# A change to a kernel

A Trainium2 kernel in raw Bass. Each change is traced through the code before it is run; then its result is given, and at the end why.

## The inputs

From the reference program:

~~~python
kernel_name = 'mk_seq_postln_d1_jaxref_r8_b83ff8'
~~~

The reference program's inputs, by name, type and shape:

~~~text
L0_attn_x: float32 [16, 256, 128]
L0_attn_Wq: float32 [128, 128]
L0_attn_bq: float32 [128]
L0_attn_Wk: float32 [128, 128]
L0_attn_bk: float32 [128]
L0_attn_Wv: float32 [128, 128]
L0_attn_bv: float32 [128]
L0_attn_Wo: float32 [128, 128]
L0_attn_bo: float32 [128]
L0_attn_head_mask: float32 [16]
L0_ffn_Wfc_s: float32 [128, 512]
L0_ffn_bfc_s: float32 [512]
L0_ffn_Wproj_s: float32 [512, 128]
L0_ffn_bproj_s: float32 [128]
L0_ffn_Wr: float32 [128, 8]
L0_ffn_Wfc: float32 [8, 128, 512]
L0_ffn_bfc: float32 [8, 512]
L0_ffn_Wproj: float32 [8, 512, 128]
L0_ffn_bproj: float32 [8, 128]
~~~

## The kernel

This version passes the check below. Parts that the changes do not touch are left out, as marked.

~~~python
from contextlib import ExitStack
import concourse.bass as bass
from concourse import mybir
F32 = mybir.dt.float32
BF16 = mybir.dt.bfloat16
F16 = mybir.dt.float16
ACT = mybir.ActivationFunctionType
ALU = mybir.AluOpType
AX_X = mybir.AxisListType.X
P = 128
D = 128
HEADS = 16
DH = D // HEADS
BATCHES = 16
SEQ = 256
TOKENS = BATCHES * SEQ
TILES = SEQ // P
HALF = HEADS // 2
PAIRS = HEADS // 2
QUADS = HEADS // 4
EPS = 1e-5
SCORE_SCALE = float(DH) ** -0.5
TERMS = 3
BAND = 32
BANDS = P // BAND
IN_BAND = HEADS // BANDS
# ... lines 27 to 36 stand in the diff
class Batch:
    def __init__(self, n):
        self.n = n
        self.par = n % 2
        self.half = n // 2
    def exists(self):
        return 0 <= self.n < BATCHES
def ring_order():
    at = {("q", 0): 0, ("k", 0): 1}
    for t in range(STEPS):
        for p in range(PAIRS):
            if Batch(t - 2).exists():
                at["pair", t - 2, p] = len(at)
            if p == Q_AT and Batch(t + 1).exists():
                at["q", t + 1] = len(at)
            if p == K_AT and Batch(t + 1).exists():
                at["k", t + 1] = len(at)
            if p == TURN_AT and turned_in(t) is not None:
                at["turned", turned_in(t)] = len(at)
            if p == LOGIT_AT and turned_in(t) is not None:
                at["logits", turned_in(t)] = len(at)
            if p == LOGIT_AT and t in COUNT_STEPS:
                at["counts", COUNT_STEPS[t]] = len(at)
    return at
def turned_in(t):
    g = (t - 6) // 2
    return g if t % 2 == 0 and 0 <= g < TURNED_EARLY else None
def halved_in(t):
    return turned_in(t + 1)
def run_steps(step):
    for t in range(STEPS):
        step(t)
def build_attention(nc, a):
    ctx = ExitStack()
    with ctx:
        def sb(name, shape, dt=F32):
            return ctx.enter_context(nc.sbuf_tensor(name, shape, dt))
        def ps(name, shape, dt=F32):
            return ctx.enter_context(nc.psum_tensor(name, shape, dt))
        def sem(name):
            return ctx.enter_context(nc.semaphore(name))
        qk_rows = nc.dram_tensor("qk_rows", [2, 2 * TERMS, DH, HEADS, SEQ], F16, kind="Internal").ap()
        wq = sb("wq", [D, D])
        wk = sb("wk", [D, D])
        wv = sb("wv", [D, D])
        wo = sb("wo", [D, D])
        wo_masked = sb("wo_masked", [D, D])
        bq = sb("bq", [D, 1])
        bk = sb("bk", [D, 1])
        bv = sb("bv", [D, 1])
        mask_col = sb("mask_col", [D, 1])
        bo_row = sb("bo_row", [P, D])
        bv_masked = sb("bv_masked", [D, P])
        out_bias = sb("out_bias", [P, D])
        ident = sb("ident", [P, P])
        ident16 = sb("ident16", [P, P], F16)
        minus_half = sb("minus_half", [P, TILES])
        warm = sb("warm", [P, TILES])
        blank = sb("blank", [P, 2 * SEQ], F16)
        x_t = sb("x_t", [D, 3, SEQ])
        x_in = sb("x_in", [P, 2, TILES, D])
        xb = sb("xb", [P, TILES, D])
        z = sb("z", [P, TILES, D])
        qk = sb("qk", [D, 2, SEQ])
        qk_parts = sb("qk_parts", [D, 2, 2, 2, SEQ], F16)
        qk_stack = sb("qk_stack", [P, 2, 2, IN_BAND, SEQ], F16)
        q_stack, k_stack = qk_stack[:, :, 0], qk_stack[:, :, 1]
        v_aug = sb("v_aug", [P, 2, TILES, HEADS, 32])
        row_max = sb("row_max", [P, HEADS, TILES])
        max_scaled = sb("max_scaled", [P, 2, HALF * TILES])
        max_parts = sb("max_parts", [P, 2, MAX_PARTS, HALF * TILES], F16)
        max_t = sb("max_t", [MAX_PARTS * HALF * TILES, 2, P], F16)
        probs = sb("probs", [P, PROBS, 2, TILES, SEQ])
        av = sb("av", [P, 2, SEQ])
        sum_inv = sb("sum_inv", [P, 2 * HEADS])
        heads_out = sb("heads_out", [P, TILES, D])
        heads_t = sb("heads_t", [D, SEQ])
        stats = sb("stats", [P, TILES, 6])
        mean_var = sb("mean_var", [P, TILES, 2])
        var_eps = sb("var_eps", [P, TILES])
# ... lines 117 to 127 left out
        place = ring_order()
        def ring(key):
            return ring_ps[:, place[key] % 2]
        def ring16(key):
            return ring(key)[:, 0].rearrange("p t q -> p (t q)").bitcast(F16)
        def filled(key):
            return place[key] + 1
# ... lines 135 to 237 left out
        def _(pool):
# ... lines 239 to 303 left out
            def step(t):
# ... lines 305 to 311 left out
                placer.send(PLACED.get(t, (0, 0))[0])
# ... lines 313 to 320 left out
                placer.send(PLACED.get(t, (0, 0))[1])
            run_steps(step)
        @block.scalar
        def _(act):
# ... lines 325 to 383 left out
            def step(t):
# ... lines 385 to 416 left out
                if t in COUNT_STEPS:
                    share_gap(nc, act, a, COUNT_STEPS[t])
# ... lines 419 to 424 left out
                if t in COUNT_STEPS:
                    take_counts(COUNT_STEPS[t])
                if late.exists():
                    exp_pair(late, 7)
            act.wait_ge(consts_made, 2)
            nc.scalar.activation(warm[:], minus_half[:], ACT.Exp).then_inc(warmed, 1)
            act.wait_ge(qk_weights_in, 64)
            evacuate("q", Batch(0), bq)
            evacuate("k", Batch(0), bk)
            run_steps(step)
        @block.vector
        def _(dve):
            nc.vector.memset(blank[:], 0.0).then_inc(blank_made, 1)
            nc.vector.memset(k_stack, MAX_UNIT).then_inc(k_cleared, 1)
            nc.vector.memset(v_aug[:], 0.0).then_inc(bv_made, 1)
            dve.wait_ge(bv_made, 1)
            for s in range(2):
                nc.vector.memset(v_aug[:, :, :, s * HALF:(s + 1) * HALF, 16 * s + DH:16 * s + DH + 1], 1.0).then_inc(bv_made, 1)
            dve.wait_ge(weights_in, 64)
            nc.vector.tensor_tensor(bv_masked[:], bv[:].to_broadcast([D, P]), mask_col[:].to_broadcast([D, P]), ALU.mult)\
              .then_inc(bv_made, 1)
            nc.vector.tensor_tensor(wo_masked[:], wo[:], mask_col[:].to_broadcast([D, D]), ALU.mult).then_inc(bv_made, 1)
            dve.wait_ge(bias_ps, 1)
            dve.wait_ge(bcast_in, 16)
            nc.vector.tensor_tensor(out_bias[:], bias_sum, bo_row[:], ALU.add).then_inc(bias_made, 1)
            def largest(b, h):
                dve.wait_ge(scores_ready, HEADS * b.n + h + 1)
                if h % HALF == 0 and b.n >= 1:
                    dve.wait_ge(max_split, (2 * b.n + h // HALF - 1) * 3)
                nc.vector.tensor_reduce(row_max[:, h], s1_ps[:, h % 2], AX_X, ALU.max, negate=True).then_inc(max_done, 1)
            blocks = misc_ps[:].rearrange("p (n r) -> p n r", r=16)
            def invert_sums(b):
                dve.wait_ge(av_turned, b.n + 1)
                if b.n >= 1:
                    dve.wait_ge(heads_turned, b.n)
                nc.vector.reciprocal(sum_inv[:].unsqueeze(2), blocks[:, :, DH:DH + 1]).then_inc(normalised, 1)
            def normalise(b):
                dve.wait_ge(normalised, 2 * b.n + 1)
                nc.vector.tensor_tensor(heads_out[:].rearrange("p t (h d) -> p (t h) d", d=DH), blocks[:, :, 0:DH],
                                        sum_inv[:].unsqueeze(2).to_broadcast([P, 2 * HEADS, DH]), ALU.mult)\
                  .then_inc(normalised, 1)
            def add_residual(b):
                dve.wait_ge(y_ready, b.n + 1)
                if b.n >= 1:
                    dve.wait_ge(x1_made, 2 * b.n)
                dve.wait_ge(xb_made, b.n + 1)
                nc.vector.tensor_tensor(z[:], half_ps.rearrange("p (t d) -> p t d", d=D), xb[:], ALU.add).then_inc(z_made, 1)
            def take_stats(b):
                dve.wait_ge(z_made, b.n + 1)
                for t in range(TILES):
                    nc.vector.bn_stats(stats[:, t], z[:, t]).then_inc(stats_done, 1)
            def take_mean(b):
                dve.wait_ge(stats_done, 4 * b.n + 2)
                if b.n >= 1:
                    dve.wait_ge(x1_made, 2 * b.n)
                for t in range(TILES):
                    nc.vector.bn_aggr(mean_var[:, t], stats[:, t]).then_inc(stats_done, 1)
            router = Router(nc, dve, a)
            def logits_taken(c):
                dve.wait_ge(ring_emptied, emptied(("logits", SHARES[c][1] // GROUP - 1)))
            def counts_taken(c):
                dve.wait_ge(ring_emptied, emptied(("counts", c)))
            def halve(g):
                dve.wait_ge(x1_made, 4 * g + 4)
                cut_rows(nc, dve, a, g)
            def step(t):
                now, last, gone = Batch(t - 1), Batch(t - 3), Batch(t - 4)
                if now.exists():
                    largest(now, 0)
                    largest(now, 1)
                if gone.exists():
                    add_residual(gone)
                if now.exists():
                    largest(now, 2)
                if gone.exists():
                    take_stats(gone)
                if now.exists():
                    largest(now, 3)
                if gone.exists():
                    take_mean(gone)
                if t == 3:
                    router.split()
# ... lines 507 to 513 stand in the diff
                    for h in range(4, 8):
# ... lines 515 to 521 stand in the diff
                    invert_sums(last)
                    normalise(last)
                if now.exists():
                    for h in range(8, 12):
# ... lines 526 to 532 stand in the diff
                    halve(halved_in(t))
# ... lines 534 to 546 stand in the diff
            def make_bias_sum():
                pe.wait_ge(bv_made, 5)
                pe.wait_ge(weights_in, 64)
                nc.tensor.matmul(bias_sum, bv_masked[:], wo[:], start=True, stop=True).then_inc(bias_ps, 1)
                pe.wait_ge(consts_made, 4)
            begun = [0]
            def begin(key):
                assert place[key] == begun[0]
                if begun[0] >= 2:
                    pe.wait_ge(ring_emptied, begun[0] - 1)
                begun[0] += 1
            def keep_clock(times):
                if begun[0] >= 2:
                    pe.wait_ge(ring_emptied, begun[0] - 1)
                for _ in range(times):
                    nc.tensor.matmul(ring_ps[:, begun[0] % 2, 1].rearrange("p t q -> p (t q)"), blank[:, 0:P], blank[:],
                                     start=True, stop=True)
            def band_of(stack, b, h, rows):
                lo = h // IN_BAND * BAND
                return stack[lo:lo + rows, b.par, h % IN_BAND]
            def wait_for_scores(b, h):
                if h % HALF == 0:
                    pe.wait_ge(stacks_in[b.par][h // HALF], 32 * (b.half + 1))
                if b.n >= 1 or h >= 2:
                    pe.wait_ge(max_done, HEADS * b.n + h - 1)
            def scores(b, h, t):
                mm = nc.tensor.matmul(s1_ps[:, h % 2, t], band_of(q_stack, b, h, TERM_ROWS)[:, t * P:(t + 1) * P],
                                      band_of(k_stack, b, h, TERM_ROWS), start=True, stop=True)
                if t == TILES - 1:
                    mm.then_inc(scores_ready, 1)
            def wait_for_shifted(b, n):
                p = n // 2
                if b.n == 0 and n == 0:
                    keep_clock(14)
                if n % HALF == 0:
                    pe.wait_ge(max_in[n // HALF], 32 * (b.n + 1))
                if n % 2 == 0:
                    begin(("pair", b.n, p))
            def shifted_scores(b, n, t):
                p, h, rows = n // 2, n ^ 4, TERM_ROWS + MAX_PARTS
                mm = nc.tensor.matmul(ring(("pair", b.n, p))[:, n % 2, t], band_of(k_stack, b, h, rows)[:, t * P:(t + 1) * P],
                                      band_of(q_stack, b, h, rows), start=True, stop=True)
                if n % 2 and t == TILES - 1:
                    mm.then_inc(ring_filled, 1)
            def quad(b, n):
                g = n ^ 1
                r, s = g // 2, g % 2
                pe.wait_ge(ring_emptied, emptied(("pair", b.n, 2 * n + 1)))
                if n == 0:
                    pe.wait_ge(v_evacuated, 2 * b.n + 2)
                    if b.n >= 1:
                        pe.wait_ge(av_evacuated, b.n)
                    else:
                        pe.wait_ge(bias_made, 1)
                for t in range(TILES):
                    for j in range(4):
                        mm = nc.tensor.matmul(av_ps[32 * j:32 * j + 32, r], v_aug[:, b.par, t, s * HALF + r * 4 + j],
                                              probs[:, (PAIRS * b.n + 2 * n + j // 2) % PROBS, j % 2, t], start=(s == 1 and t == 0),
                                              stop=(s == 0 and t == 1))
                mm.then_inc(quad_done, 1)
            def turn_max(b, half):
                pe.wait_ge(max_split, (2 * b.n + half) * 3 + 3)
                nc.tensor.transpose(turned_max, max_parts[:, half].rearrange("p r n -> p (r n)"), ident16[:])\
                  .then_inc(max_turned, 1)
            def project(which, b, w):
                key = (which, b.n)
                begin(key)
                if which == "q":
                    pe.wait_ge(xt_in[b.n % 3], 16 * (b.n // 3 + 1))
                nc.tensor.matmul(ring(key)[:, 0, 0], w[:], x_t[:, b.n % 3], start=True, stop=True).then_inc(ring_filled, 1)
            def project_v(b):
                for t in range(TILES):
                    mm = nc.tensor.matmul(half_ps[:, t * D:(t + 1) * D], x_t[:, b.n % 3, t * P:(t + 1) * P], wv[:],
                                          start=True, stop=True)
                mm.then_inc(v_projected, 1)
            def turn_av(b):
                pe.wait_ge(av_evacuated, b.n + 1)
                for t in range(TILES):
                    for r in range(2):
                        mm = nc.tensor.transpose(misc_ps[:, (t * 2 + r) * P:(t * 2 + r + 1) * P],
# ... lines 627 to 652 left out
            def step(t):
                ahead, new, now, late, last, gone = (Batch(t - back) for back in range(-1, 5))
                for p in range(PAIRS):
# ... lines 656 to 683 left out
                                pe.wait_ge(max_evacuated, 2 * late.n + 1)
                            turn_max(late, 1)
                    if p == 2 and now.exists():
                        if now.n == 0:
                            pe.wait_ge(weights_in, 64)
                        if late.exists():
                            pe.wait_ge(max_evacuated, 2 * late.n + 2)
                        project_v(now)
                        if not last.exists():
                            keep_clock(2)
                    if p == TURN_AT and turned_in(t) is not None:
                        turn(turned_in(t))
                    if p == 3:
                        if ahead.exists():
                            project("k", ahead, wk)
                        if not now.exists() and last.exists():
                            keep_clock(4)
                        if last.exists():
                            if now.exists():
                                pe.wait_ge(v_evacuated, 2 * now.n + 2)
                            elif late.exists():
                                pe.wait_ge(max_evacuated, 2 * late.n + 2)
                            else:
                                pe.wait_ge(z_made, gone.n + 1)
                            turn_av(last)
                        elif now.exists():
                            keep_clock(2)
                    if p == 4 and late.exists():
                        quad(late, 0)
                    elif p == 4 and now.exists():
                        keep_clock(3)
                    if p == 5:
                        if late.exists():
                            quad(late, 1)
                        elif now.exists():
                            keep_clock(3)
                        if now.exists():
                            if last.exists():
                                pe.wait_ge(normalised, 2 * last.n + 2)
                            else:
                                pe.wait_ge(v_evacuated, 2 * now.n + 2)
                            turn_max(now, 0)
                    if p == 6:
                        if last.exists():
                            if now.exists():
                                pe.wait_ge(max_evacuated, 2 * now.n + 1)
                            if not now.exists():
                                keep_clock(4)
                            turn_heads(last)
                        elif now.exists():
                            keep_clock(2)
                    if p == LOGIT_AT and turned_in(t) is not None:
                        find_logits(turned_in(t))
                    if p == LOGIT_AT and t in COUNT_STEPS:
                        count(COUNT_STEPS[t])
                    if p == 7:
                        if late.exists():
                            quad(late, 2)
                        elif now.exists():
                            keep_clock(3)
            pe.wait_ge(qk_weights_in, 64)
            project("q", Batch(0), wq)
            project("k", Batch(0), wk)
            make_bias_sum()
            pe.wait_ge(blank_made, 1)
            keep_clock(20)
            run_steps(step)
I32 = mybir.dt.int32
U32 = mybir.dt.uint32
EXPERTS = 8
SHARED = EXPERTS
ALL = EXPERTS + 1
HIDDEN = 512
CHUNKS = HIDDEN // P
FC, PROJ = 0, HIDDEN
BOTH = HIDDEN + CHUNKS * D
TOP = 2
TOKEN_TILES = TOKENS // P
GROUP = 4
GROUPS = TOKEN_TILES // GROUP
# ... lines 764 to 770 stand in the diff
ROW = D + 2
ROW16 = 2 * ROW
TABLE_LEN = -(-(SLOT_BLOCKS + 4) // 4) * 4
STAGES = 3
FIRST_CAST, FIRST_SPLIT = 3, 4
GATE, DEST = D, D + 1
NOWHERE = 1 << 20
X_UNIT = 64.0
W_UNIT = 2048.0
UNIT = X_UNIT * W_UNIT
ROUTING_CONSTS = 22
COUNTS = EXPERTS * max(hi - lo for lo, hi in SHARES)
MOST_BLOCKS = TOKENS // BLOCK
FAR_BELOW = -3.0e38
class Tile:
    def __init__(self, u, c, back, count):
        self.n = u * 4 + (c - back)
        self.buf = (c - back) % 4
        self.count = count
        self.fixed = isinstance(u, int)
    def exists(self):
        return not self.fixed or 0 <= self.n < self.count
    def since(self, n):
        return not self.fixed or self.n >= n
def run_tiles(step, steps):
    for s in range(steps):
        step(s // 4, s % 4)
def make_moe_buffers(nc, a, ctx):
    def sb(name, shape, dt=F32):
        return ctx.enter_context(nc.sbuf_tensor(name, shape, dt))
    a["x1_all"] = sb("x1_all", [P, TOKEN_TILES, D])
    a["rows1"] = sb("rows1", [P, TOKEN_TILES, ROW])
    a["rows2"] = sb("rows2", [P, TOKEN_TILES, ROW])
    a["w16"] = sb("w16", [P, 2, ALL, BOTH], F16)
    a["b16"] = sb("b16", [P, ALL + 1, P], F16)
    a["b_units_in"] = sb("b_units", [P, ALL, CHUNKS])
    a["wr16"] = sb("wr16", [D, 2, EXPERTS], F16)
    a["pick"] = sb("pick", [P, CHUNKS, P], F16)
    a["ident_h"] = sb("ident_h", [P, P], F16)
    a["before"] = sb("before", [P, P], BF16)
    a["ones16"] = sb("ones16", [P, P], BF16)
    a["counting"] = sb("counting", [P, TABLE_LEN], I32)
    a["number"] = sb("number", [P, TABLE_LEN])
    a["from_end"] = sb("from_end", [P, EXPERTS])
    a["block_start"] = sb("block_start", [P, MOST_BLOCKS])
    a["ones8"] = sb("ones8", [P, EXPERTS])
    a["not_first"] = [sb(f"not_first{c}", [P, EXPERTS, hi - lo]) for c, (lo, hi) in enumerate(SHARES)]
    a["w_router"] = sb("w_router", [D, EXPERTS])
    a["logits"] = sb("logits", [P, TOKEN_TILES, EXPERTS])
    a["hot"] = sb("hot", [P, TOP, TOKEN_TILES, EXPERTS])
    a["chosen"] = sb("chosen", [P, TOKEN_TILES, EXPERTS], BF16)
    a["gap"] = sb("gap", [P, TOKEN_TILES])
    a["exp_gap"] = sb("exp_gap", [P, TOKEN_TILES])
    a["in_tile"] = sb("in_tile", [P, COUNTS])
    a["ahead_of"] = sb("ahead_of", [P, COUNTS])
    a["slot_at"] = sb("slot_at", [P, TOP, TOKEN_TILES], U32)
    a["passing"] = sb("passing", [P, len(SHARES), EXPERTS])
    for name, width in (("taken", EXPERTS), ("blocks", EXPERTS), ("shift", EXPERTS), ("end", EXPERTS), ("free", 1)):
        a[name] = sb(name, [P, len(SHARES) + 1, width])
    most = max(hi - lo for lo, hi in SHARES)
    a["rest"] = sb("rest", [P, most, EXPERTS])
    a["best"] = sb("best", [P, TOP, most])
    a["score"] = sb("score", [P, most, EXPERTS])
    a["first"] = sb("first", [P, most])
    a["gate1"] = sb("gate1", [P, most])
    a["up_to"] = sb("up_to", [P, COUNTS])
    a["base2"] = sb("base2", [P, COUNTS])
    a["rank"] = sb("rank", [P, most, EXPERTS])
    a["over"] = sb("over", [P, most, EXPERTS])
    a["full"] = sb("full", [P, EXPERTS, MOST_BLOCKS])
    for name in ("extra", "fresh", "delta", "base", "some", "more"):
        a[name] = sb(name, [P, EXPERTS])
    for name in ("gap_made", "gap_exp", "chosen_made", "counts_copied", "slots_known", "routed", "router_split",
                 "weights_high", "weights_low", "biases_in", "units_in", "state_made"):
        a[name] = ctx.enter_context(nc.semaphore(name))
    a["weights_in"] = [ctx.enter_context(nc.semaphore(f"weights_in_{k}")) for k in range(STAGES)]
    a["rows_copied"] = [ctx.enter_context(nc.semaphore(f"rows_copied{c}")) for c in range(len(SHARES))]
    a["router_in"] = ctx.enter_context(nc.semaphore("router_in"))
    a["routing_consts"] = ctx.enter_context(nc.semaphore("routing_consts"))
    a["empty_row"] = sb("empty_row", [P, ROW])
    a["slots"] = nc.dram_tensor("slots", [SLOT_TILES * P, ROW], F32, kind="Internal").ap()
    a["results"] = nc.dram_tensor("results", [TOP * TOKENS, D], F32, kind="Internal").ap()
    a["empty_made"] = ctx.enter_context(nc.semaphore("empty_made"))
    a["x16"] = sb("x16", [D, TOKEN_TILES, 2, P], F16)
    for name in ("x_high", "x_low"):
        a[name] = ctx.enter_context(nc.semaphore(name))
    a["rows_placed"] = ctx.enter_context(nc.semaphore("rows_placed"))
    a["slots_emptied"] = [ctx.enter_context(nc.semaphore(f"slots_emptied{k}")) for k in range(2)]
def load_for_moe(sp, a, w_stage, b32, t):
    if t == 0:
        sp.dma_start(a["w_router"][:], a["w_r"]).then_inc(a["router_in"], 16)
    if t == 1:
        sp.dma_start(a["b_units_in"][:], a["b_units"]).then_inc(a["units_in"], 16)
        sp.wait_ge(a["routing_consts"], 2)
        for row in (0, 32):
            sp.dma_start(b32[row:row + CHUNKS, ALL], a["b_fc_shared"].rearrange("(c m) -> c m", m=P)).then_inc(a["biases_in"], 16)
            sp.dma_start(b32[row:row + 1, 0:ALL], a["b_proj"].unsqueeze(0)).then_inc(a["biases_in"], 16)
    e = t - FIRST_LOADED
    if 0 <= e < ALL:
        if e >= STAGES:
            sp.wait_ge(a["weights_low"], 2 * (e - STAGES + 2))
        sp.dma_start(w_stage[:, e % STAGES, FC:FC + HIDDEN], a["w_fc"][:, e]).then_inc(a["weights_in"][e % STAGES], 16)
        sp.dma_start(w_stage[:, e % STAGES, PROJ:BOTH], a["w_proj"][:, e]).then_inc(a["weights_in"][e % STAGES], 16)
    lo = (t - FIRST_EMPTIED) * EMPTY_TILES
    if 0 <= lo < SLOT_TILES:
        if lo == 0:
            sp.wait_ge(a["empty_made"], 2)
        hi = min(SLOT_TILES, lo + EMPTY_TILES)
        sp.dma_start(a["slots"][lo * P:hi * P].rearrange("(s p) r -> p s r", p=P),
                     a["empty_row"][:].unsqueeze(1).to_broadcast([P, hi - lo, ROW]))\
          .then_inc(a["slots_emptied"][int(lo >= FIRST_TILES)], 16)
def copy_rows(sp, a, g):
    tiles = slice(g * GROUP, (g + 1) * GROUP)
    sp.wait_ge(a["x_low"], g + 1)
    sp.dma_start(a["rows2"][:, tiles, 0:D], a["rows1"][:, tiles, 0:D]).then_inc(a["rows_copied"][share_of(g * GROUP)], 16)
def share_of(tile):
    return [c for c, (lo, hi) in enumerate(SHARES) if lo <= tile < hi][0]
def make_routing_constants(nc, pool, a, b32):
    ident_h, before, ones16, pick, not_first, counting, number, from_end, block_start, rows1, rows2 = (
        a[k] for k in ("ident_h", "before", "ones16", "pick", "not_first", "counting", "number", "from_end",
                       "block_start", "rows1", "rows2"))
    routing_consts = a["routing_consts"]
    nc.gpsimd.memset(ident_h[:], 0.0).then_inc(routing_consts, 1)
    nc.gpsimd.memset(b32[:], 0.0).then_inc(routing_consts, 1)
    pool.wait_ge(routing_consts, 2)
    nc.gpsimd.affine_select(out=ident_h[:], in_=ident_h[:], compare_op=ALU.not_equal, fill=1.0, base=0,
                            pattern=[[-1, P]], channel_multiplier=1).then_inc(routing_consts, 1)
    nc.gpsimd.memset(before[:], 1.0).then_inc(routing_consts, 1)
    nc.gpsimd.memset(ones16[:], 1.0).then_inc(routing_consts, 1)
    nc.gpsimd.memset(pick[:], 0.0).then_inc(routing_consts, 1)
    for flags in not_first:
        nc.gpsimd.memset(flags[:], 1.0).then_inc(routing_consts, 1)
    nc.gpsimd.memset(a["ones8"][:], 1.0).then_inc(routing_consts, 1)
    nc.gpsimd.iota(counting[:], pattern=[[1, TABLE_LEN]], base=0, channel_multiplier=0).then_inc(routing_consts, 1)
    nc.gpsimd.iota(rows1[:].bitcast(I32)[:, :, DEST:DEST + 1], pattern=[[TOP, TOKEN_TILES], [0, 1]], base=0,
                   channel_multiplier=TOP * TOKEN_TILES).then_inc(routing_consts, 1)
    nc.gpsimd.iota(rows2[:].bitcast(I32)[:, :, DEST:DEST + 1], pattern=[[TOP, TOKEN_TILES], [0, 1]], base=1,
                   channel_multiplier=TOP * TOKEN_TILES).then_inc(routing_consts, 1)
    pool.wait_ge(routing_consts, 13)
    nc.gpsimd.affine_select(out=before[:], in_=before[:], compare_op=ALU.is_gt, fill=0.0, base=0,
                            pattern=[[1, P]], channel_multiplier=-1).then_inc(routing_consts, 1)
    for flags in not_first:
        nc.gpsimd.memset(flags[:, :, 0:1], 0.0).then_inc(routing_consts, 1)
    nc.gpsimd.tensor_copy(number[:], counting[:]).then_inc(routing_consts, 1)
    for n, row in enumerate((0, 32)):
        nc.gpsimd.affine_select(out=pick[:], in_=pick[:], compare_op=ALU.not_equal, fill=X_UNIT, base=-row,
                                pattern=[[-1, CHUNKS], [0, P]], channel_multiplier=1).then_inc(routing_consts, 1)
        pool.wait_ge(routing_consts, 19 + n)
    nc.gpsimd.tensor_scalar(from_end[:], number[:, 0:EXPERTS], -1.0, float(EXPERTS), ALU.mult, ALU.add)\
      .then_inc(routing_consts, 1)
    nc.gpsimd.tensor_scalar(block_start[:], number[:, 0:MOST_BLOCKS], float(BLOCK), 0.0, ALU.mult, ALU.add)\
      .then_inc(routing_consts, 1)
def cut_rows(nc, dve, a, g):
    tiles = slice(g * GROUP, (g + 1) * GROUP)
    parts = a["rows1"][:].bitcast(F16)
    nc.vector.tensor_scalar(parts[:, tiles, 0:D], a["x1_all"][:, tiles], X_UNIT, 1.0, ALU.mult, ALU.mult)\
      .then_inc(a["x_high"], 1)
    dve.wait_ge(a["x_high"], g + 1)
    nc.vector.scalar_tensor_tensor(out=parts[:, tiles, D:2 * D], in0=a["x1_all"][:, tiles], scalar=X_UNIT,
                                   in1=parts[:, tiles, 0:D], op0=ALU.mult, op1=ALU.subtract).then_inc(a["x_low"], 1)
def turn_rows(nc, pe, a, turned, g):
    parts = a["rows1"][:].bitcast(F16)
    pe.wait_ge(a["routing_consts"], ROUTING_CONSTS)
    pe.wait_ge(a["x_low"], g + 1)
    for k in range(GROUP):
        for part in range(2):
            mm = nc.tensor.transpose(turned[:, (2 * k + part) * P:(2 * k + part + 1) * P],
                                     parts[:, g * GROUP + k, part * D:(part + 1) * D], a["ident_h"][:])
    return mm
def group_logits(nc, pe, a, to, g):
    x16, wr16 = a["x16"], a["wr16"]
    pe.wait_ge(a["router_split"], 2)
    for k in range(GROUP):
        n = g * GROUP + k
        of = to[:, k * EXPERTS:(k + 1) * EXPERTS]
        nc.tensor.matmul(of, x16[:, n, 0], wr16[:, 0], start=True, stop=False)
        nc.tensor.matmul(of, x16[:, n, 0], wr16[:, 1], start=False, stop=False)
        mm = nc.tensor.matmul(of, x16[:, n, 1], wr16[:, 0], start=False, stop=True)
    return mm
def share_counts(nc, pe, a, c, ahead_ps, total_ps):
    lo, hi = SHARES[c]
    used, width = a["chosen"][:, lo:hi].rearrange("p t e -> p (t e)"), (hi - lo) * EXPERTS
    pe.wait_ge(a["chosen_made"], c + 1)
    nc.tensor.matmul(ahead_ps[:, 0:width], a["before"][:], used, start=True, stop=True)
    return nc.tensor.matmul(total_ps[:, 0:width], a["ones16"][:], used, start=True, stop=True)
def share_gap(nc, act, a, c):
    tiles = slice(*SHARES[c])
    act.wait_ge(a["gap_made"], c + 1)
    nc.scalar.activation(a["exp_gap"][:, tiles], a["gap"][:, tiles], ACT.Exp, scale=1.0 / UNIT).then_inc(a["gap_exp"], 1)
def take_share_counts(nc, a, c, ahead_ps, total_ps):
    lo, hi = SHARES[c]
    width = (hi - lo) * EXPERTS
    nc.scalar.activation(a["in_tile"][:, 0:width].rearrange("p (e t) -> p t e", e=EXPERTS),
                         total_ps[:, 0:width].rearrange("p (t e) -> p t e", e=EXPERTS), ACT.Copy).then_inc(a["counts_copied"], 1)
    return nc.scalar.activation(a["ahead_of"][:, 0:width], ahead_ps[:, 0:width], ACT.Copy)
class Router:
    def __init__(self, nc, dve, a):
        self.nc, self.dve, self.a = nc, dve, a
    def then(self, instruction, signal=None):
        a = self.a
        instruction.then_inc(a["routed"], 1)
        a["routed_so_far"] = a.get("routed_so_far", 0) + 1
        self.dve.wait_ge(a["routed"], a["routed_so_far"])
        if signal is not None:
            self.dve.sem_inc(signal, 1)
    def split(self):
        nc, dve, a, then = self.nc, self.dve, self.a, self.then
        dve.wait_ge(a["router_split"], 1)
        nc.vector.scalar_tensor_tensor(out=a["wr16"][:, 1], in0=a["w_router"][:], scalar=W_UNIT, in1=a["wr16"][:, 0], op0=ALU.mult,
                                       op1=ALU.subtract).then_inc(a["router_split"], 1)
        dve.wait_ge(a["routing_consts"], ROUTING_CONSTS)
        for name in ("taken", "blocks", "shift", "end", "free"):
            then(nc.vector.memset(a[name][:, 0], 0.0))
    def pick(self, c, k):
        nc, a, then = self.nc, self.a, self.then
        tiles, n = slice(*SHARES[c]), SHARES[c][1] - SHARES[c][0]
        TE = [P, n, EXPERTS]
        hot, best, score, first = a["hot"], a["best"][:, :, 0:n], a["score"][:, 0:n], a["first"][:, 0:n]
        of = a["logits"][:, tiles] if k == 0 else a["rest"][:, 0:n]
        if k == 1:
            then(nc.vector.scalar_tensor_tensor(out=of, in0=hot[:, 0, tiles], scalar=FAR_BELOW, in1=a["logits"][:, tiles],
                                                op0=ALU.mult, op1=ALU.add))
        then(nc.vector.tensor_reduce(best[:, k], of, AX_X, ALU.max))
        if k == 1:
            then(nc.vector.tensor_tensor(a["gap"][:, tiles], best[:, 1], best[:, 0], ALU.subtract), a["gap_made"])
        then(nc.vector.tensor_tensor(score, of, best[:, k].unsqueeze(2).to_broadcast(TE), ALU.is_equal))
        then(nc.vector.tensor_tensor(score, score, a["from_end"][:].unsqueeze(1).to_broadcast(TE), ALU.mult))
        then(nc.vector.tensor_reduce(first, score, AX_X, ALU.max))
        then(nc.vector.tensor_tensor(hot[:, k, tiles], score, first.unsqueeze(2).to_broadcast(TE), ALU.is_equal))
        if k == 1:
            then(nc.vector.tensor_tensor(a["chosen"][:, tiles], hot[:, 0, tiles], hot[:, 1, tiles], ALU.add), a["chosen_made"])
    def gate(self, c):
        nc, dve, a, then = self.nc, self.dve, self.a, self.then
        tiles, n = slice(*SHARES[c]), SHARES[c][1] - SHARES[c][0]
# ... lines 1005 to 1010 left out
    def reserve(self, c):
        nc, dve, a, then = self.nc, self.dve, self.a, self.then
        n = SHARES[c][1] - SHARES[c][0]
        width = n * EXPERTS
        up_to, extra, fresh, delta = a["up_to"], a["extra"], a["fresh"], a["delta"]
        passing, base = a["passing"][:, c], a["base"][:]
        dve.wait_ge(a["counts_copied"], c + 1)
        then(nc.vector.tensor_tensor_scan(up_to[:, 0:width], a["not_first"][c][:].rearrange("p e t -> p (e t)"),
                                          a["in_tile"][:, 0:width], 0.0, ALU.mult, ALU.add))
        up_to = up_to[:, 0:width].rearrange("p (e t) -> p e t", e=EXPERTS)
        then(nc.vector.tensor_tensor(a["taken"][:, c + 1].unsqueeze(2), a["taken"][:, c].unsqueeze(2), up_to[:, :, n - 1:n], ALU.add))
        then(nc.vector.tensor_tensor(a["full"][:], a["taken"][:, c + 1].unsqueeze(2).to_broadcast([P, EXPERTS, MOST_BLOCKS]),
                                     a["block_start"][:].unsqueeze(1).to_broadcast([P, EXPERTS, MOST_BLOCKS]), ALU.is_gt))
        then(nc.vector.tensor_reduce(a["blocks"][:, c + 1], a["full"][:], AX_X, ALU.add))
        then(nc.vector.tensor_tensor(extra[:], a["blocks"][:, c + 1], a["blocks"][:, c], ALU.subtract))
        then(nc.vector.tensor_tensor_scan(fresh[:], a["ones8"][:], extra[:], 0.0, ALU.mult, ALU.add))
        then(nc.vector.tensor_tensor(passing, fresh[:], a["free"][:, c].to_broadcast([P, EXPERTS]), ALU.add))
        then(nc.vector.tensor_tensor(fresh[:], passing, extra[:], ALU.subtract))
        then(nc.vector.scalar_tensor_tensor(out=delta[:], in0=fresh[:], scalar=float(BLOCK), in1=a["end"][:, c], op0=ALU.mult,
                                            op1=ALU.subtract))
        then(nc.vector.tensor_tensor(base, a["taken"][:, c], a["shift"][:, c], ALU.add))
    def rank(self, c):
        nc, a, then = self.nc, self.a, self.then
        n = SHARES[c][1] - SHARES[c][0]
        width, TE, ET = n * EXPERTS, [P, n, EXPERTS], [P, EXPERTS, n]
        in_tile, up_to, base2 = (a[k][:, 0:width].rearrange("p (e t) -> p e t", e=EXPERTS) for k in ("in_tile", "up_to", "base2"))
        ahead_of = a["ahead_of"][:, 0:width].rearrange("p (t e) -> p t e", e=EXPERTS)
        rank, over = a["rank"][:, 0:n], a["over"][:, 0:n]
        then(nc.vector.tensor_tensor(base2, up_to, in_tile, ALU.subtract))
        then(nc.vector.tensor_tensor(base2, base2, a["base"][:].unsqueeze(2).to_broadcast(ET), ALU.add))
        then(nc.vector.tensor_tensor(rank, ahead_of, base2.rearrange("p e t -> p t e"), ALU.add))
        then(nc.vector.tensor_tensor(over, rank, a["end"][:, c].unsqueeze(1).to_broadcast(TE), ALU.is_ge))
        then(nc.vector.tensor_tensor(over, over, a["delta"][:].unsqueeze(1).to_broadcast(TE), ALU.mult))
        then(nc.vector.tensor_tensor(rank, rank, over, ALU.add))
    def place(self, c, k):
        nc, a, then = self.nc, self.a, self.then
        tiles, n = slice(*SHARES[c]), SHARES[c][1] - SHARES[c][0]
        rank, over, slot = a["rank"][:, 0:n], a["over"][:, 0:n], a["first"][:, 0:n]
        then(nc.vector.tensor_tensor(over, rank, a["hot"][:, k, tiles], ALU.mult))
        then(nc.vector.tensor_reduce(slot, over, AX_X, ALU.add))
        then(nc.vector.tensor_copy(a["slot_at"][:, k, tiles], slot), a["slots_known"])
    def move_on(self, c):
        nc, a, then = self.nc, self.a, self.then
        some, more = a["some"], a["more"]
        then(nc.vector.tensor_scalar(some[:], a["extra"][:], 1.0, None, ALU.min))
        then(nc.vector.tensor_tensor(more[:], some[:], a["delta"][:], ALU.mult))
        then(nc.vector.tensor_tensor(a["shift"][:, c + 1], a["shift"][:, c], more[:], ALU.add))
        then(nc.vector.scalar_tensor_tensor(out=more[:], in0=a["passing"][:, c], scalar=float(BLOCK), in1=some[:], op0=ALU.mult,
                                            op1=ALU.mult))
        then(nc.vector.tensor_tensor(a["end"][:, c + 1], a["end"][:, c], more[:], ALU.max))
        then(nc.vector.tensor_copy(a["free"][:, c + 1], a["passing"][:, c, EXPERTS - 1:EXPERTS]))
class Placer:
    def __init__(self, nc, pool, a):
        self.nc, self.pool, self.a = nc, pool, a
    def send(self, rows):
        nc, pool, a = self.nc, self.pool, self.a
        for _ in range(rows):
            n = a["sent_so_far"] = a.get("sent_so_far", -1) + 1
            c = [c for c, (lo, hi) in enumerate(SHARES) if TOP * lo <= n < TOP * hi][0]
            lo, hi = SHARES[c]
            k, tile = (n - TOP * lo) // (hi - lo), lo + (n - TOP * lo) % (hi - lo)
            if tile == lo:
                pool.wait_ge(a["slots_known"], TOP * c + k + 1)
                if k == 0 and c < 2:
                    first, rest = FIRST_TILES // EMPTY_TILES, -(-SLOT_TILES // EMPTY_TILES)
# ... lines 1076 to 1116 left out
def share_and_place(nc, a, x1_all, w16, b16, pick, x16, expert_of):
    ctx = ExitStack()
    with ctx:
        def sb(name, shape, dt=F32):
            return ctx.enter_context(nc.sbuf_tensor(name, shape, dt))
        def ps(name, shape, dt=F32):
            return ctx.enter_context(nc.psum_tensor(name, shape, dt))
        def sem(name):
            return ctx.enter_context(nc.semaphore(name))
        LAG, OUT = 2, 2
        LAST_GROUP, LAST_SHARE = GROUPS - 1, len(SHARES) - 1
# ... lines 1128 to 1130 left out
        passed = sb("passed", [1, TABLE_LEN, len(SHARES) * EXPERTS])
# ... lines 1132 to 1138 left out
        rows_turned, turned_taken, logits_ready, logits_taken, counts_ready, counts_taken = (
            sem("rows_turned"), sem("turned_taken_c"), sem("logits_ready"), sem("logits_taken"), sem("counts_ready"),
            sem("counts_taken"))
# ... lines 1142 to 1149 left out
        def _(sp):
            copy_rows(sp, a, LAST_GROUP)
            for c, (lo, hi) in enumerate(SHARES):
                sp.wait_ge(a["rows_copied"][c], 16 * (hi - lo) // GROUP)
        @block.gpsimd
        def _(pool):
            placer = Placer(nc, pool, a)
            placer.send(TOP * TOKEN_TILES - sum(map(sum, PLACED.values())))
# ... lines 1158 to 1188 left out
        def _(act):
# ... lines 1190 to 1210 left out
            take_share_counts(nc, a, LAST_SHARE, ahead_ps, total_ps).then_inc(counts_taken, 1)
# ... lines 1212 to 1214 left out
        def _(dve):
            router = Router(nc, dve, a)
            then = router.then
# ... lines 1218 to 1227 left out
            def make_table():
                WIDE = [1, TABLE_LEN, len(SHARES) * EXPERTS]
# ... lines 1230 to 1244 left out
            router.pick(LAST_SHARE, 0)
            router.pick(LAST_SHARE, 1)
            low(2)
            add(0)
            router.gate(LAST_SHARE)
            low(3)
            dve.wait_ge(counts_taken, 1)
            router.reserve(LAST_SHARE)
            add(1)
            router.rank(LAST_SHARE)
            low(4)
            router.place(LAST_SHARE, 0)
            add(2)
            router.place(LAST_SHARE, 1)
# ... lines 1259 to 1264 left out
def routed_experts(nc, a, w16, b16, pick, ident_h, expert_of, b_units):
    ctx = ExitStack()
    with ctx:
        def sb(name, shape, dt=F32):
            return ctx.enter_context(nc.sbuf_tensor(name, shape, dt))
        def ps(name, shape, dt=F32):
            return ctx.enter_context(nc.psum_tensor(name, shape, dt))
        def sem(name):
            return ctx.enter_context(nc.semaphore(name))
# ... lines 1274 to 1443 left out
def add_and_normalise(nc, a, x1_all):
    ctx = ExitStack()
    with ctx:
        def sb(name, shape, dt=F32):
            return ctx.enter_context(nc.sbuf_tensor(name, shape, dt))
        def sem(name):
            return ctx.enter_context(nc.semaphore(name))
# ... lines 1451 to 1578 left out
~~~

## The check

Each version is built for the chip and then run in the instruction-level simulator with its race detector on. The run must end, and the outputs must be finite and agree with the reference within bounds. A version can fail by a data race, a semaphore race, a deadlock, NaN or inf, wrong values, a read of memory that it has not written, or a refusal by the build. The simulator fills memory that was never written with NaN and refuses most reads of bytes that still belong to an earlier tile.

## Change 1, to the kernel above

~~~diff
--- before.py
+++ after.py
@@ -27,10 +27,10 @@
 TERM_ROWS = TERMS * DH
 MAX_PARTS = 2
 MAX_UNIT = 256.0
-SHARES = ((0, 12), (12, 24), (24, 32))
-COUNT_STEPS = {11: 0, 17: 1}
+SHARES = ((0, 16), (16, 32))
+COUNT_STEPS = {13: 0}
 TURNED_EARLY = 7
-PLACED = {12: (0, 2), 13: (2, 2), 14: (2, 2), 15: (2, 2), 16: (2, 2), 17: (2, 4), 18: (4, 4), 19: (4, 4)}
+PLACED = {14: (0, 2), 15: (2, 2), 16: (2, 2), 17: (2, 4), 18: (4, 4), 19: (4, 2)}
 STEPS = BATCHES + 4
 PROBS = 6
 Q_AT, K_AT, TURN_AT, LOGIT_AT = 0, 3, 2, 6
@@ -507,7 +507,7 @@
                 if t in COUNT_STEPS:
                     logits_taken(COUNT_STEPS[t])
                     router.pick(COUNT_STEPS[t], 0)
-                if t == 12:
+                if t == 14:
                     counts_taken(0)
                     router.reserve(0)
                 if now.exists():
@@ -515,7 +515,7 @@
                         largest(now, h)
                 if t in COUNT_STEPS:
                     router.pick(COUNT_STEPS[t], 1)
-                if t == 12:
+                if t == 14:
                     router.rank(0)
                     router.place(0, 0)
                 if last.exists():
@@ -526,7 +526,7 @@
                         largest(now, h)
                 if t in COUNT_STEPS:
                     router.gate(COUNT_STEPS[t])
-                if t == 12:
+                if t == 14:
                     router.place(0, 1)
                     router.move_on(0)
                 if halved_in(t) is not None:
@@ -534,13 +534,6 @@
                 if now.exists():
                     for h in range(12, HEADS):
                         largest(now, h)
-                if t == 17:
-                    counts_taken(1)
-                    router.reserve(1)
-                    router.rank(1)
-                    router.place(1, 0)
-                    router.place(1, 1)
-                    router.move_on(1)
             run_steps(step)
         @block.tensor
         def _(pe):
@@ -764,7 +757,7 @@
 EARLY_PLACED = 1
 EMPTY_TILES = 6
 FIRST_EMPTIED, FIRST_LOADED = 3, 2
-FIRST_TILES = 42
+FIRST_TILES = 48
 BLOCK = 2 * P
 SLOT_BLOCKS = TOP * TOKENS // BLOCK + EXPERTS - 1
 SLOT_TILES = 2 * SLOT_BLOCKS
~~~

### Trace

1. The diff, hunk by hunk.
 - Constants: `SHARES` goes from three ranges to two, (0,16) and (16,32). `COUNT_STEPS` becomes `{13: 0}`, and `PLACED` is a new schedule of sends.
 - Vector `step`, first to fourth places: `t == 12` becomes `t == 14` for `counts_taken(0)`, `reserve(0)`, `rank(0)`, `place(0, 0)`, `place(0, 1)` and `move_on(0)`. These touch `counts_copied`, `routed`, `slots_known`, `slot_at` and the running state.
 - Vector `step`, end: the block at `t == 17` for share 1 is removed, with its waits `counts_taken(1)` (on `ring_emptied`) and, inside `reserve(1)`, `counts_copied >= 2`.
 - Moe constants: `FIRST_TILES` goes from 42 to 48, which touches `slots_emptied` and the emptying DMAs.

2. Timing of the first share. Is the logits key for share 0 in the ring before it is asked for? `turned_in(t)` gives g = (t-6)//2 for even t, so groups 0, 1, 2, 3 stand at t = 6, 8, 10, 12. `logits_taken(0)` names group 16//4 - 1 = 3, placed at t = 12. `pick(0, 0)` runs at t = 13. The key exists and is one step old. `at["counts", 0]` enters at t = 13, p = 6, where `turned_in(13)` is None, so the tensor queue's `begin` order should match. This closes on `dve.wait_ge(ring_emptied, emptied(("logits", ...)))`.

3. Counts of share 0. `share_counts` waits `chosen_made >= 1`, signalled by the last instruction of `pick(0, 1)` in step 13. `reserve(0)` at t = 14 waits `counts_copied >= 1`. Width is 16 * 8 = 128 fp32, or 512 bytes, inside a 2 KiB bank. `COUNTS` = 8 * 16 = 128, so `in_tile`, `ahead_of`, `up_to` and `base2` follow the constant. Shapes hold.

4. The sends. `PLACED` sums to 2 + 4 + 4 + 6 + 8 + 6 = 30. Share 0 owns n from 0 to 31, so every early send is c = 0. The first, n = 0, has tile 0 and k = 0 and waits `slots_known >= 1`. n = 16 has k = 1, tile 0, and waits `slots_known >= 2`; both come from `place(0, 0)` and `place(0, 1)` in step 14. The tail is 64 - 30 = 34 sends: n = 30, 31 finish share 0, n = 32 starts share 1 and waits for 3. `LAST_SHARE` is 1, whose `place` calls in `share_and_place` bring the count to 3 and 4. The counts agree.

5. Does emptying still cover the first share? It can use at most 16 * 128 * 2 / 256 = 16 full blocks plus 7 partial ones, 23 blocks or 46 tiles, and 48 covers them. `FIRST_TILES // EMPTY_TILES` = 8 exactly, and `SLOT_BLOCKS` = 32 + 7 = 39, so 78 tiles make 13 DMAs. Eight raise `slots_emptied[0]` and five raise `slots_emptied[1]`. The placer's wait lines are partly left out; the printed counts `first, rest` = 8, 13 fit.

6. The removed block. `move_on(1)` wrote row 2 of `taken`, `shift`, `end` and `free`. Those tensors now have `len(SHARES) + 1` = 3 rows, and share 1 reads row 1, written by `move_on(0)`. No printed reader of row 2 other than `reserve`'s own `taken` and `blocks` writes remains. `rows_copied` has two semaphores; each is waited at 16 * 16 // 4 = 64, and four group copies of 16 give 64.

7. SBUF growth. Four count buffers and `rest`, `score`, `rank`, `over` each grow by 128 bytes per partition, `best` by 32, `first` and `gate1` by 16 each; the `len(SHARES)` buffers shrink. Under 1.1 KiB in all; the total cannot be formed, since buffers are left out.

8. What else depends on `len(SHARES)`? `a["not_first"]` is a list with one tensor per share, and `make_routing_constants` loops over it twice, each trip with `.then_inc(routing_consts, 1)`. The literals in that function were not in the diff: `pool.wait_ge(routing_consts, 13)`, `pool.wait_ge(routing_consts, 19 + n)`, `ROUTING_CONSTS = 22`. Do they still match?

9. With three shares, the increments before the first literal are: `ident_h` 1, `b32` 2, affine_select on `ident_h` 3, `before` 4, `ones16` 5, `pick` 6, flags 7, 8, 9, `ones8` 10, `counting` 11, iota on `rows1` 12, iota on `rows2` 13. The wait for 13 is met by exactly the last. Afterwards: `before` 14, flags 15 to 17, `number` 18, pick 19 and 20, `from_end` 21, `block_start` 22. The constant 22 is the whole total, so the passing code has no increment of `routing_consts` elsewhere that it depends on, and none is printed.

10. With two shares the flags loop gives 7 and 8. Then `ones8` 9, `counting` 10, `rows1` 11, `rows2` 12. The next line on the same queue is `pool.wait_ge(routing_consts, 13)`. Every remaining increment (affine_select on `before`, the zero flags, `number`, `pick`, `from_end`, `block_start`) is behind that wait on the Pool queue. The value stays at 12. Could another engine raise it? Printed uses elsewhere are waits only: `load_for_moe` waits 2, `turn_rows` and `Router.split` wait `ROUTING_CONSTS`. Even past this point the total would be 20, below 22.

11. Consequences. The Pool engine stops in setup or wherever the left-out caller stands. `Router.split` at t = 3 on the Vector queue waits for 22 and stops too; `turn_rows` on the tensor queue would stop likewise, and then the other engines run out of work. The Trainium skill's page on debugging hangs names an unsatisfiable set of semaphore waits as a usual cause of a kernel-level hang. Nothing in it depends on data or schedule.

12. Weighing. The share arithmetic, sends and emptying close. The build's space is a small open risk. The wait for 13 against 12 increments is certain on every schedule and precedes any routing output, so the forecast is that the run never ends: the Pool queue stalls on `routing_consts` and the Vector queue stalls behind it.

Verdict before the run: it deadlocks (chance of passing: 3 in 100).

### Result

The version deadlocked.

~~~text
DeadlockException: Deadlock detected!
simulate(): machine quiescent with 24 timeline(s) still parked — deadlock:
  core 0 I-1147: parked on SemWait { wait: SyncWait { sync_type: semaphore, id: 142, ant_name: Some("qk_split"), wait_mode: sem_ge_imm, wait_value: Some(4), wait_reg: None }, receive_overhead_ns: 8 }
  core 0 I-1943: parked on SemWait { wait: SyncWait { sync_type: semaphore, id: 149, ant_name: Some("scores_ready"), wait_mode: sem_ge_imm, wait_value: Some(9), wait_reg: None }, receive_overhead_ns: 7 }
[cut]
~~~

## Trying a fix

Step 10 found it: 12 increments precede the Pool wait for 13, and the total is 20. I-1943 needs `scores_ready` at 9, the value in `largest` for batch 0, head 8; I-1147 needs `qk_split` at 4. Both are likely starved behind Pool. Three literals need recounting.

~~~diff
--- before.py
+++ after.py
@@ -772,5 +772,5 @@
 W_UNIT = 2048.0
 UNIT = X_UNIT * W_UNIT
-ROUTING_CONSTS = 22
+ROUTING_CONSTS = 20
 COUNTS = EXPERTS * max(hi - lo for lo, hi in SHARES)
 MOST_BLOCKS = TOKENS // BLOCK
@@ -900,5 +900,5 @@
     nc.gpsimd.iota(rows2[:].bitcast(I32)[:, :, DEST:DEST + 1], pattern=[[TOP, TOKEN_TILES], [0, 1]], base=1,
                    channel_multiplier=TOP * TOKEN_TILES).then_inc(routing_consts, 1)
-    pool.wait_ge(routing_consts, 13)
+    pool.wait_ge(routing_consts, 12)
     nc.gpsimd.affine_select(out=before[:], in_=before[:], compare_op=ALU.is_gt, fill=0.0, base=0,
                             pattern=[[1, P]], channel_multiplier=-1).then_inc(routing_consts, 1)
@@ -909,5 +909,5 @@
         nc.gpsimd.affine_select(out=pick[:], in_=pick[:], compare_op=ALU.not_equal, fill=X_UNIT, base=-row,
                                 pattern=[[-1, CHUNKS], [0, P]], channel_multiplier=1).then_inc(routing_consts, 1)
-        pool.wait_ge(routing_consts, 19 + n)
+        pool.wait_ge(routing_consts, 17 + n)
     nc.gpsimd.tensor_scalar(from_end[:], number[:, 0:EXPERTS], -1.0, float(EXPERTS), ALU.mult, ALU.add)\
       .then_inc(routing_consts, 1)
~~~

The second iota brings 12. Then `before` gives 13, the two flags 14 and 15, `number` 16, the two `pick` writes 17 and 18, `from_end` 19 and `block_start` 20, so all three waits match. SBUF space is settled, since the version reached simulation. The remaining risk is a second fault in left-out lines that assume three shares, such as the placer's waits or the tail; the printed counts fit two. Chance of passing: 82 in 100.

The patched version passed the check.

The run confirms that recounting the three literals cures the deadlock, and that the shares, sends, emptying and SBUF layout of the change work in the simulator; the patched version was not run on a chip. The waits regain their exact counts, with no added order and no part of the change given up. No run tested the hunks singly, so their separate need rests on the count. That the parked waits were starved behind Pool leans on left-out lines.

## Why change 1 failed

The rule comes from the code: a `wait_ge` whose missing increments all stand behind it on its own queue can never pass. `make_routing_constants` takes the lengths of its two flags loops from `SHARES`, but its literals do not. What protected these lines before the change was that three shares made each literal agree with its count.

Mending only the first wait would move the stop: the wait after the first `pick` select would still ask for 19 against 17.

A chip would hang too: the Trainium skill's hang page lists unsatisfiable semaphore waits as a cause. Not run.

The trace in hindsight. The trace's forecast of a deadlock was right. Step 10 decided it; steps 9 and 10 recount correctly.

False: step 1, "first to fourth places": `t == 12` changes in three places. Step 6, "`move_on(1)` wrote row 2 of `taken`, `shift`, `end` and `free`": `move_on` writes `shift`, `end` and `free` only; `taken`, like `blocks`, is written by `reserve`, so share 1 reads those two from `reserve(0)`, not from `move_on(0)`. Step 8, "literals in that function", lists `ROUTING_CONSTS = 22`, which is a module constant. Step 11, "`Router.split` at t = 3 on the Vector queue waits for 22 and stops too": the parked wait on `scores_ready` fits `largest` at t = 1, so Vector likely stopped earlier. The same step has the tensor queue stop at `turn_rows`, which is first reached at t = 6; since `scores_ready` never reached 9, that queue had stopped by batch 0, head 8, at t = 1.

Step 11 left the caller's place open. Steps 2, 5, 6 and 7 leaned partly on left-out lines; the patched version keeps the new shares, sends and emptying, so its pass settles those doubts for this check, SBUF space included.

To carry over. When a change alters the length of a list that a loop turns into semaphore increments, recount every literal wait and total on that semaphore, including waits outside the diff.
